# Splitting the softmax normalisation of the attention loop into one half per PSUM sum bank, with semaphores per half

A Trainium2 kernel in raw Bass, reviewed for correctness before it was run.

## The reference

~~~python
import numpy as np
import jax
import jax.numpy as jnp
def _softmax(x, axis=-1):
    return jax.nn.softmax(x, axis=axis)
def _gelu(x):
    return jax.nn.gelu(x, approximate=True)
def _silu(x):
    return jax.nn.silu(x)
def _sigmoid(x):
    return jax.nn.sigmoid(x)
def _layernorm(x, axis=-1, eps=1e-05):
    m = jnp.mean(x, axis=axis, keepdims=True)
    v = jnp.var(x, axis=axis, keepdims=True)
    return (x - m) / jnp.sqrt(v + eps)
def _scatter_add(tgt, idx, src, axis=0):
    return tgt.at[idx].add(src)
def _segment_sum(src, seg, n):
    return jax.ops.segment_sum(src, seg, n)
kernel_name = 'mk_prb_d1_jaxref_r8_5b982f'
def setup_inputs(seed: int=0):
    np.random.seed(seed)
    _w = jnp.asarray
    def _L0_attn_setup():
        import jax, jax.numpy as jnp
        import numpy as np
        B, T, D = (2, 256, 512)
        H = 32
        HKV = 1
        HD = D // H
        key = jax.random.key(seed)
        ks = jax.random.split(key, 9)
        s = lambda fan_in: 1.0 / np.sqrt(fan_in)
        return {'x': jax.random.normal(ks[0], (B, T, D), dtype=jnp.float32), 'wq_w': jax.random.normal(ks[1], (H * HD, D), dtype=jnp.float32) * s(D), 'wq_b': jax.random.normal(ks[2], (H * HD,), dtype=jnp.float32) * 0.02, 'wk_w': jax.random.normal(ks[3], (HKV * HD, D), dtype=jnp.float32) * s(D), 'wk_b': jax.random.normal(ks[4], (HKV * HD,), dtype=jnp.float32) * 0.02, 'wv_w': jax.random.normal(ks[5], (HKV * HD, D), dtype=jnp.float32) * s(D), 'wv_b': jax.random.normal(ks[6], (HKV * HD,), dtype=jnp.float32) * 0.02, 'wo_w': jax.random.normal(ks[7], (D, H * HD), dtype=jnp.float32) * s(H * HD), 'wo_b': jax.random.normal(ks[8], (D,), dtype=jnp.float32) * 0.02}
    _L0_attn_in = _L0_attn_setup()
    def _L0_ffn_setup():
        import jax, jax.numpy as jnp
        import numpy as np
        _TRIPLES = [(1, 2, 3), (1, 4, 5), (1, 7, 6), (2, 4, 6), (2, 5, 7), (3, 4, 7), (3, 6, 5)]
        def _oct_struct():
            S = np.zeros((8, 8, 8), np.float32)
            S[0, 0, 0] = 1.0
            for i in range(1, 8):
                S[0, i, i] = 1.0
                S[i, 0, i] = 1.0
                S[i, i, 0] = -1.0
            for a, b, c in _TRIPLES:
                for x, y, z in ((a, b, c), (b, c, a), (c, a, b)):
                    S[x, y, z] = 1.0
                    S[y, x, z] = -1.0
            return jnp.asarray(S)
        S_OCT = _oct_struct()
        N_EMBD = 512
        HIDDEN = 1366
        def ternary_dequant(W):
            scale = jnp.mean(jnp.abs(W))
            Wq = scale * jnp.clip(jnp.round(W / scale), -1.0, 1.0)
            return W + jax.lax.stop_gradient(Wq - W)
        def oct_ternary_linear(xp, W):
            Wq = ternary_dequant(W)
            M = jnp.einsum('jik,jod->koid', S_OCT, Wq)
            return jnp.einsum('...id,koid->...ko', xp, M)
        key = jax.random.key(seed)
        k1, k2, k3, k4 = jax.random.split(key, 4)
        B, T = (2, 256)
        d8, h8 = (N_EMBD // 8, HIDDEN // 8)
        std_in = 1.0 / np.sqrt(N_EMBD)
        std_h = 1.0 / np.sqrt(HIDDEN)
        return {'x': jax.random.normal(k1, (B, T, N_EMBD), jnp.float32), 'w_gate': jax.random.normal(k2, (8, h8, d8), jnp.float32) * std_in, 'w_up': jax.random.normal(k3, (8, h8, d8), jnp.float32) * std_in, 'w_down': jax.random.normal(k4, (8, d8, h8), jnp.float32) * std_h}
    _L0_ffn_in = _L0_ffn_setup()
    _d = {'L0_attn_x': _L0_attn_in['x'], 'L0_attn_wq_w': _L0_attn_in['wq_w'], 'L0_attn_wq_b': _L0_attn_in['wq_b'], 'L0_attn_wk_w': _L0_attn_in['wk_w'], 'L0_attn_wk_b': _L0_attn_in['wk_b'], 'L0_attn_wv_w': _L0_attn_in['wv_w'], 'L0_attn_wv_b': _L0_attn_in['wv_b'], 'L0_attn_wo_w': _L0_attn_in['wo_w'], 'L0_attn_wo_b': _L0_attn_in['wo_b'], 'L0_ffn_w_gate': _L0_ffn_in['w_gate'], 'L0_ffn_w_up': _L0_ffn_in['w_up'], 'L0_ffn_w_down': _L0_ffn_in['w_down']}
    _x0 = _d['L0_attn_x']
    _d['L0_attn_x'] = jax.random.normal(jax.random.fold_in(jax.random.key(seed), 1), (2, 512, 512), dtype=_x0.dtype)
    del _x0
    return _d
def reference(L0_attn_x, L0_attn_wq_w, L0_attn_wq_b, L0_attn_wk_w, L0_attn_wk_b, L0_attn_wv_w, L0_attn_wv_b, L0_attn_wo_w, L0_attn_wo_b, L0_ffn_w_gate, L0_ffn_w_up, L0_ffn_w_down):
    def _L0_attn_ref(x, wq_w, wq_b, wk_w, wk_b, wv_w, wv_b, wo_w, wo_b):
        import jax, jax.numpy as jnp
        import numpy as np
        B, T, D = (2, 256, 512)
        H = 32
        HKV = 1
        HD = D // H
        b, t, d = x.shape
        q = (x @ wq_w.T + wq_b).reshape(b, t, H, HD)
        k = (x @ wk_w.T + wk_b).reshape(b, t, HKV, HD)
        v = (x @ wv_w.T + wv_b).reshape(b, t, HKV, HD)
        k1 = k[:, :, 0, :]
        v1 = v[:, :, 0, :]
        scores = jnp.einsum('bqhd,bkd->bhqk', q, k1) / jnp.sqrt(jnp.float32(HD))
        causal = jnp.tril(jnp.ones((t, t), dtype=bool))
        scores = jnp.where(causal, scores, -jnp.inf)
        weights = jax.nn.softmax(scores, axis=-1)
        attn = jnp.einsum('bhqk,bkd->bqhd', weights, v1)
        attn = attn.reshape(b, t, H * HD)
        return attn @ wo_w.T + wo_b
    def _L0_ffn_ref(x, w_gate, w_up, w_down):
        import jax, jax.numpy as jnp
        import numpy as np
        _TRIPLES = [(1, 2, 3), (1, 4, 5), (1, 7, 6), (2, 4, 6), (2, 5, 7), (3, 4, 7), (3, 6, 5)]
        def _oct_struct():
            S = np.zeros((8, 8, 8), np.float32)
            S[0, 0, 0] = 1.0
            for i in range(1, 8):
                S[0, i, i] = 1.0
                S[i, 0, i] = 1.0
                S[i, i, 0] = -1.0
            for a, b, c in _TRIPLES:
                for x, y, z in ((a, b, c), (b, c, a), (c, a, b)):
                    S[x, y, z] = 1.0
                    S[y, x, z] = -1.0
            return jnp.asarray(S)
        S_OCT = _oct_struct()
        N_EMBD = 512
        HIDDEN = 1366
        def ternary_dequant(W):
            scale = jnp.mean(jnp.abs(W))
            Wq = scale * jnp.clip(jnp.round(W / scale), -1.0, 1.0)
            return W + jax.lax.stop_gradient(Wq - W)
        def oct_ternary_linear(xp, W):
            Wq = ternary_dequant(W)
            M = jnp.einsum('jik,jod->koid', S_OCT, Wq)
            return jnp.einsum('...id,koid->...ko', xp, M)
        B, T, D = x.shape
        xp = x.reshape(B, T, 8, D // 8)
        gate = oct_ternary_linear(xp, w_gate).reshape(B, T, -1)
        up = oct_ternary_linear(xp, w_up).reshape(B, T, -1)
        h = jax.nn.silu(gate) * up
        hp = h.reshape(B, T, 8, h.shape[-1] // 8)
        out = oct_ternary_linear(hp, w_down).reshape(B, T, D)
        return out
    x = L0_attn_x
    xn = _layernorm(x, axis=-1)
    x = x + _L0_attn_ref(xn, L0_attn_wq_w, L0_attn_wq_b, L0_attn_wk_w, L0_attn_wk_b, L0_attn_wv_w, L0_attn_wv_b, L0_attn_wo_w, L0_attn_wo_b) + _L0_ffn_ref(xn, L0_ffn_w_gate, L0_ffn_w_up, L0_ffn_w_down)
    return x
_drawn_inputs = setup_inputs
def setup_inputs(seed=0):
    import zlib
    import numpy as np
    out = dict(_drawn_inputs(seed))
    spreads = {}
    factors = {'L0_attn_wq_b': 8.0, 'L0_attn_wk_b': 8.0, 'L0_attn_wv_b': 3.051, 'L0_attn_wo_b': 3.055}
    for name, (base, spread) in spreads.items():
        noise = np.random.default_rng([zlib.crc32(name.encode()), seed]).standard_normal(out[name].shape)
        drawn = base * np.exp(spread * noise) if base else spread * noise
        out[name] = jnp.asarray(drawn.astype(out[name].dtype))
    for name, factor in factors.items():
        out[name] = (out[name] * factor).astype(out[name].dtype)
    return out
~~~

## The kernel before

This version passed the check below.

Parts that the change does not touch are left out, as marked.

~~~python
import numpy as np
import concourse.bass as bass
from concourse import mybir
from contextlib import ExitStack
FP32 = mybir.dt.float32
BF16 = mybir.dt.bfloat16
FP16 = mybir.dt.float16
ALU = mybir.AluOpType
ACT = mybir.ActivationFunctionType
AX = mybir.AxisListType
P = 128
B, T, D = 2, 512, 512
TOK = B * T
NT = TOK // P
TT = T // P
DC = D // P
H, HD = 32, 16
VW = 3 * HD + 1
SW = 64
J, OD, HID = 8, D // 8, 170
F = J * HID
MF = -(-F // P)
FL = F - (MF - 1) * P
GH = 4
NG = B * H // GH
GB = NG // B
GW = GH * T
PAIRS = [(0, 0), (0, 1), (0, 2), (1, 0), (1, 1), (2, 0)]
BANDS = len(PAIRS) * HD
ROWS = BANDS + 2
SLOTS = 4
BLOCKS = [(kc, t) for t in range(TT) for kc in range(t + 1)]
NBLK = len(BLOCKS)
UNITS = [(0, (0, 1, 2, 3), 4), (1, (0, 1, 2, 3), 2), (2, (0, 1), 1), (2, (2, 3), 1), (3, (0, 1), 1), (3, (2, 3), 1)]
NU = len(UNITS)
UNIT_AT = {0: 0, 2: 1, 3: 2, 5: 3, 7: 4, 9: 5}
SUMS_AT = [[], [], [(2, 0), (2, 1)], [(2, 2), (2, 3)], [(3, 0)], [(3, 1)], [(3, 2)], [(3, 3), (1, 0)],
           [(1, 1), (1, 2)], [(1, 3), (0, 0), (0, 1), (0, 2), (0, 3)]]
FIRST_SUMS, FIRST_TILE_3, FIRST_LOW_TILES = (min(s for s, sums in enumerate(SUMS_AT) if any(t in tiles for t, _ in sums))
                                             for tiles in ((0, 1, 2, 3), (3,), (0, 1)))
LAST_BLOCK = [max(s for s, (_, u) in enumerate(BLOCKS) if u == t) for t in range(TT)]
MAXIMA_AT = 3
LOW_DVE = (3, 6, 8)
LOW_AFTER = (2, 4, 5)
LOW_POOL = [s for s in range(NBLK) if s not in LOW_DVE]
EPS = 1e-5
XS = 1024.0
HS = 0.125
PS = 1024.0
MASKED = -1e30
def build(nc, x, wqT, wkT, wvT, woT, bq, bk, bv, bo, wg, wu, wd, signs, bands, out):
    ctx = ExitStack()
    with ctx:
        def sb(name, shape, dt=FP32):
            return ctx.enter_context(nc.sbuf_tensor(name, shape, dt))
        def sem(name):
            return ctx.enter_context(nc.semaphore(name))
# ... lines 58 to 121 left out
        ps = ctx.enter_context(nc.psum_tensor("ps", [P, 8, 512], FP32))
        q_dram = nc.dram_tensor("q_parts", [3, D, TOK], BF16, kind="Internal").ap()
        m_dram = nc.dram_tensor("minus_maxima", [NG, 2 * GH * TT, P], BF16, kind="Internal").ap()
# ... lines 125 to 132 left out
        q_ready, q1_ready, qf_ready, qr_ready, q2_ready, q3_ready = (sem("q_ready"), sem("q1_ready"), sem("qf_ready"),
                                                                     sem("qr_ready"), sem("q2_ready"), sem("q3_ready"))
        q_out = [sem("q_out0"), sem("q_out1")]
        k_ready, kf_ready, kchain, v_ready, vsb_ready = (sem("k_ready"), sem("kf_ready"), sem("kchain"), sem("v_ready"),
                                                         sem("vsb_ready"))
        wsum_ready, total_ready, total_read, schain, scales_ready = (sem("wsum_ready"), sem("total_ready"), sem("total_read"),
                                                                     sem("schain"), sem("scales_ready"))
        neg_done, tern_done, built = sem("neg_done"), sem("tern_done"), sem("built")
        gate_ready, up_ready, sig_ready, gated_ready = sem("gate_ready"), sem("up_ready"), sem("sig_ready"), sem("gated_ready")
        hid_ready, hhi_ready, hlo_ready = sem("hid_ready"), sem("hhi_ready"), sem("hlo_ready")
        mdt_ready, mdT_ready, down_ready, down_used = sem("mdt_ready"), sem("mdT_ready"), sem("down_ready"), sem("down_used")
        stack_ld = [sem("stack_ld0"), sem("stack_ld1")]
        mrow_st = [sem("mrow_st0"), sem("mrow_st1")]
        mrow_ld = [sem("mrow_ld0"), sem("mrow_ld1")]
        rows_ready, rows_used, m1_ready, mparts_ready = sem("rows_ready"), sem("rows_used"), sem("m1_ready"), sem("mparts_ready")
        mt_ready, mt_read, cols_ready, exp_ready = sem("mt_ready"), sem("mt_read"), sem("cols_ready"), sem("exp_ready")
        high_ready, low_ready, plow_ready = sem("high_ready"), sem("low_ready"), sem("plow_ready")
        vchain, osum_ready = sem("vchain"), sem("osum_ready")
        sums_ready, rden_ready, normed = sem("sums_ready"), sem("rden_ready"), sem("normed")
        at_ready, attnT_ready, o_ready, y_ready, y_out = (sem("at_ready"), sem("attnT_ready"), sem("o_ready"), sem("y_ready"),
                                                          sem("y_out"))
        block = ctx.enter_context(nc.Block())
        STEPS = [(-1, -1, "m"), (-1, 0, "mr"), (-1, 1, "mre"), (0, 0, "mres"), (0, 1, "mreswp"), "loop",
                 (6, 0, "mreswp"), (6, 1, "reswp"), (6, 2, "eswp"), (6, 3, "swp")]
        LOOPED = (1, 6)
        def group(i, o):
            return 2 * i + o
        @block.sync
        def _(sp):
            x_t = x.rearrange("(n p) d -> p n d", p=P)
            for i in range(2):
                sp.dma_start(x_sb[:, 2 * i:2 * i + 2, :], x_t[:, 2 * i:2 * i + 2, :]).then_inc(x_ld[i], 16)
            sp.dma_start(wq_sb[:], wqT.rearrange("(c p) n -> p c n", p=P)).then_inc(wq_ld, 16)
            for i in range(2, 4):
# ... lines 167 to 177 left out
            def load_stack(i, o):
                g = group(i, o)
                for r, (part, _) in enumerate(PAIRS):
                    sp.dma_start(
                        qstack[r * HD:(r + 1) * HD, bass.ds((g % SLOTS) * GW, GW)].rearrange("d (h t) -> d h t", h=GH),
                        q_dram[part, bass.ds((g % GB) * GH * HD, GH * HD), bass.ds((g // GB) * T, T)]
                        .rearrange("(h d) t -> d h t", d=HD)).then_inc(stack_ld[o % 2], 16)
            def load_maxima(i, o):
                g = group(i, o)
                sp.wait_ge(mt_read, g + 1)
                sp.dma_start(m_dram[bass.ds(g, 1)].squeeze(0), mrows[:, o % 2, :]).then_inc(mrow_st[o % 2], 16)
                sp.wait_ge(mrow_st[o % 2], 16 * (i + o // 2 + 1))
                sp.dma_start(qstack[BANDS:ROWS, bass.ds((g % SLOTS) * GW, GW)],
                             m_dram[bass.ds(g, 1)].squeeze(0).rearrange("(r s) q -> r (s q)", r=2)).then_inc(mrow_ld[o % 2], 16)
            sp.wait_ge(q_out[0], 16 * B * DC // 2)
            sp.wait_ge(q_out[1], 16 * B * DC // 2)
# ... lines 194 to 199 left out
            load_stack(0, 3)
            def step(i, o, what, stack):
                if stack:
                    sp.wait_ge(cols_ready, NBLK * (group(i, o) + 1))
                    load_stack(i, o + 4)
                if "r" in what:
# ... lines 206 to 219 left out
        def _(pool):
# ... lines 221 to 223 left out
            nc.gpsimd.memset(half[:], -0.5).then_inc(filled, 1)
            nc.gpsimd.memset(v_sb[:, :, VW - 1:VW], 1.0).then_inc(filled, 1)
            pool.wait_ge(filled, 8)
            nc.gpsimd.memset(kstack[BANDS:ROWS, :], 1.0).then_inc(filled, 1)
# ... lines 228 to 279 left out
            nc.gpsimd.tensor_tensor(x_sb[:], x_sb[:], bo_sb[:].unsqueeze(1).to_broadcast([P, NT, D]),
                                    ALU.add).then_inc(xb_ready, 1)
            def hidden_low(m, b, rows):
                n = 2 * m + b
# ... lines 284 to 286 left out
                nc.gpsimd.tensor_tensor(hbuf[0:rows, 1, bass.ds(m, 1), cols].squeeze(1), hid[0:rows, b, :],
                                        hbuf[0:rows, 0, bass.ds(m, 1), cols].squeeze(1), ALU.subtract).then_inc(hlo_ready, 1)
            pool.wait_ge(q_out[0], 16 * B * DC // 2)
            pool.wait_ge(q_out[1], 16 * B * DC // 2)
# ... lines 291 to 293 left out
            for b in range(B):
                hidden_low(MF - 1, b, FL)
            def step(i, o, what):
                if "e" not in what:
                    return
# ... lines 299 to 311 left out
        def _(act):
            act.dma_start(wk_sb[:], wkT.rearrange("(c p) n -> p c n", p=P)).then_inc(wkv_ld, 16)
            act.dma_start(wv_sb[:], wvT.rearrange("(c p) n -> p c n", p=P)).then_inc(wkv_ld, 16)
            act.dma_start(bq_sb[:], bq).then_inc(small_ld, 16)
            act.dma_start(bk_sb[:], bk).then_inc(small_ld, 16)
            act.dma_start(bv_sb[:], bv.rearrange("(a n) -> a n", a=1).to_broadcast([P, HD])).then_inc(small_ld, 16)
            act.dma_start(bo_sb[:], bo.rearrange("(a n) -> a n", a=1).to_broadcast([P, D])).then_inc(small_ld, 16)
            act.dma_start(signs_sb[:].rearrange("p a c k -> p (a c k)"), signs).then_inc(small_ld, 16)
            act.dma_start(bands_sb[:], bands).then_inc(small_ld, 16)
            def q_first(u):
                s = u % 2
                act.wait_ge(q_ready, u + 1)
                if u >= 2:
                    act.wait_ge(q_out[s], 16 * (u // 2))
                nc.scalar.activation(qpart[:, 0, s, :], ps[:, 2 + u % DC, :], ACT.Identity,
                                     bias=bq_sb[:, u % DC:u % DC + 1]).then_inc(q1_ready, 1)
            def q_second(u):
                s = u % 2
                act.wait_ge(qr_ready, u + 1)
                nc.scalar.activation(qpart[:, 1, s, :], qr[:, s, :], ACT.Copy).then_inc(q2_ready, 1)
            for b in range(B):
                for n in range(b * TT, (b + 1) * TT):
                    act.wait_ge(xt_ready, n + 1)
                    src = ps[:, n % 2, :].rearrange("p (c q) -> p c q", c=DC)
                    nc.scalar.activation(xnT[:, :, n * P:(n + 1) * P], src, ACT.Copy).then_inc(xnT_ready, 1)
                    nc.scalar.activation(xhi[:, :, n * P:(n + 1) * P], src, ACT.Copy, scale=XS).then_inc(xhi_ready, 1)
                act.wait_ge(small_ld, 16 * 6)
                for m in range(DC):
                    u = b * DC + m
                    q_first(u)
                    if u:
                        q_second(u - 1)
                act.wait_ge(k_ready, b + 1)
                if b:
                    act.wait_ge(kchain, 9 * b)
                nc.scalar.activation(kf, ps[0:BANDS, 6, :], ACT.Identity, bias=bk_sb[:, 0:1]).then_inc(kf_ready, 1)
            q_second(B * DC - 1)
            act.wait_ge(kchain, 9 * B)
            act.wait_ge(scales_ready, 1)
            def hidden(m, b, rows):
                n = 2 * m + b
                cols = slice(b * T, (b + 1) * T)
                act.wait_ge(gate_ready, n + 1)
                nc.scalar.activation(sig[0:rows, b, :], ps[0:rows, 2 * b, :], ACT.Sigmoid,
                                     scale=gscale[0:rows, 0:1]).then_inc(sig_ready, 1)
                act.wait_ge(hid_ready, n + 1)
                nc.scalar.activation(hbuf[0:rows, 0, bass.ds(m, 1), cols].squeeze(1), hid[0:rows, b, :],
                                     ACT.Copy).then_inc(hhi_ready, 1)
# ... lines 360 to 362 left out
            for b in range(B):
                hidden(MF - 1, b, FL)
            for m in range(MF):
                rows = P if m < MF - 1 else FL
                act.wait_ge(mdt_ready, m + 1)
                nc.scalar.activation(mdT[0:rows, m, :], ps[0:rows, 4 + m % 2, 0:D // 2].bitcast(FP16),
                                     ACT.Copy).then_inc(mdT_ready, 1)
            def step(i, o, what):
                if "e" not in what:
                    return
                e, par = group(i, o + 1), (o + 1) % 2
                for s in range(NBLK + 1):
                    if s < NBLK:
                        act.wait_ge(cols_ready, NBLK * e + s + 1)
                        if s == 0 and "w" in what:
                            act.wait_ge(sums_ready, e - 1)
                        if "s" in what:
                            if s in LOW_DVE:
                                act.wait_ge(low_ready, len(LOW_DVE) * (e - 1) + LOW_DVE.index(s) + 1)
                            else:
                                act.wait_ge(plow_ready, len(LOW_POOL) * (e - 1) + LOW_POOL.index(s) + 1)
                        nc.scalar.activation(full[:, s, :], ps[:, 4 + s % 2, :], ACT.Exp,
                                             scale=float(HD) ** -0.5).then_inc(exp_ready, 1)
                    if s:
                        h = s - 1
                        act.wait_ge(exp_ready, NBLK * e + h + 1)
                        nc.scalar.activation(probs[:, par, h, 0, :], full[:, h, :], ACT.Copy).then_inc(high_ready, 1)
            for st in STEPS:
                if st == "loop":
                    with act.Fori(*LOOPED) as i:
                        for o in range(2):
                            step(i, o, "mreswp")
                else:
                    step(*st)
            for t in range(NT):
                act.wait_ge(at_ready, t + 1)
                if t >= 2:
                    act.wait_ge(o_ready, t - 1)
                nc.scalar.activation(attnT[:, t % 2], ps[:, t % 2, :].rearrange("p (c q) -> p c q", c=DC),
                                     ACT.Copy).then_inc(attnT_ready, 1)
        @block.vector
        def _(dve):
            def statistics(b):
# ... lines 406 to 412 left out
                t = slice(b * TT, (b + 1) * TT)
                nc.vector.tensor_scalar(vare[:, t], mv[:, t, 1], EPS, None, ALU.add).then_inc(vare_ready, 1)
            def normalise(b):
                dve.wait_ge(rstd_ready, b + 1)
                for n in range(b * TT, (b + 1) * TT):
                    if b:
                        dve.wait_ge(xt_ready, n - TT + 1)
                    nc.vector.tensor_scalar(xn[:, n % TT, :], x_sb[:, n, :], mv[:, n, 0:1], rstd[:, n:n + 1],
                                            ALU.subtract, ALU.mult).then_inc(xn_ready, 1)
            def x_low(b):
                dve.wait_ge(xnT_ready, (b + 1) * TT)
                dve.wait_ge(xhi_ready, (b + 1) * TT)
                t = slice(b * T, (b + 1) * T)
                for c in range(DC):
                    last = nc.vector.scalar_tensor_tensor(out=xlo[:, c, t], in0=xnT[:, c, t], scalar=XS,
                                                          in1=xhi[:, c, t], op0=ALU.mult, op1=ALU.subtract)
                last.then_inc(xlo_ready, 1)
            def q_full(u):
                s = u % 2
# ... lines 432 to 434 left out
                nc.vector.tensor_scalar(qf[:, s, :], ps[:, 2 + u % DC, :], bq_sb[:, u % DC:u % DC + 1], None,
                                        ALU.add).then_inc(qf_ready, 1)
            vlinks = [0]
            def vlink(ins):
                vlinks[0] += 1
                ins.then_inc(vchain, 1)
                dve.wait_ge(vchain, vlinks[0])
            def v_parts(b):
                dve.wait_ge(v_ready, b + 1)
# ... lines 444 to 449 left out
                nc.vector.tensor_tensor(vp[:, 2], vr[:], vp[:, 1], ALU.subtract).then_inc(vsb_ready, 1)
            def expand(w, kind, dst):
                cols = slice(w * F, (w + 1) * F)
                if w:
# ... lines 454 to 459 left out
                for c in range(DC):
                    for k in range(J):
                        j = (2 * c) ^ k
                        last = nc.vector.tensor_scalar(dst[:, c, k * HID:(k + 1) * HID], tern[:, j * HID:(j + 1) * HID],
                                                       signs_sb[:, kind, c, k:k + 1], None, ALU.mult)
                last.then_inc(built, 1)
            statistics(0)
            normalise(0)
# ... lines 468 to 476 left out
            dve.wait_ge(total_ready, 1)
            nc.vector.tensor_scalar(scale[:], ps[:, 7, 0:3], 1.0 / (2 * F * OD), None, ALU.mult).then_inc(total_read, 1)
            dve.wait_ge(total_read, 1)
            nc.vector.tensor_scalar(thr[:], scale[:], 0.5, None, ALU.mult).then_inc(schain, 1)
            nc.vector.tensor_scalar(nthr[:], scale[:], -0.5, None, ALU.mult).then_inc(schain, 1)
            nc.vector.tensor_scalar(gscale[:], scale[:, 0:1], 1.0 / XS, None, ALU.mult).then_inc(schain, 1)
            nc.vector.tensor_scalar(fprod[:], scale[:, 0:1], scale[:, 1:2], 1.0 / HS, ALU.mult, ALU.mult).then_inc(schain, 1)
            dve.wait_ge(schain, 4)
            nc.vector.tensor_scalar(fscale[:], fprod[:], scale[:, 2:3], None, ALU.mult).then_inc(scales_ready, 1)
            expand(0, 0, mg)
            x_low(0)
# ... lines 488 to 496 left out
            def hidden(m, b, rows, first=False):
                n = 2 * m + b
                dve.wait_ge(sig_ready, n + 1)
                nc.vector.scalar_tensor_tensor(out=gated[0:rows, b, :], in0=ps[0:rows, 2 * b, :], scalar=HS / (XS * XS),
                                               in1=sig[0:rows, b, :], op0=ALU.mult, op1=ALU.mult).then_inc(gated_ready, 1)
                dve.wait_ge(gated_ready, n + 1)
                dve.wait_ge(up_ready, n + 1)
                if not first:
                    dve.wait_ge(hlo_ready, n - 1)
                nc.vector.tensor_tensor(hid[0:rows, b, :], ps[0:rows, 2 * b + 1, :], gated[0:rows, b, :],
                                        ALU.mult).then_inc(hid_ready, 1)
            for b in range(B):
                hidden(0, b, P, first=True)
            expand(2, 1, md)
            with dve.Fori(1, MF - 1) as m:
                for b in range(B):
                    hidden(m, b, P)
            for b in range(B):
                hidden(MF - 1, b, FL)
            dve.wait_ge(xb_ready, 1)
            with dve.Fori(0, NT // 2) as i:
                for o in range(2):
                    dve.wait_ge(down_ready, 2 * i + o + 1)
                    row = x_sb[:, bass.ds(2 * i + o, 1), :].squeeze(1)
                    nc.vector.scalar_tensor_tensor(out=row, in0=ps[:, 6 + o, :], scalar=fscale[:, 0:1], in1=row,
                                                   op0=ALU.mult, op1=ALU.add).then_inc(down_used, 1)
            def attention(i, o):
                g = group(i, o)
                dve.wait_ge(sums_ready, g + 1)
                sums = ps[:, 6:8, :].rearrange("p b (s e) -> p (b s) e", e=SW)
                nc.vector.reciprocal(rden[:].rearrange("p t h -> p (t h)"), sums[:, :, VW - 1]).then_inc(rden_ready, 1)
                nc.vector.tensor_reduce(osum[:].rearrange("p t h d -> p (t h) d"),
                                        sums[:, :, 0:3 * HD].rearrange("p s (r d) -> p s d r", r=3),
                                        axis=AX.X, op=ALU.add).then_inc(osum_ready, 1)
                dve.wait_ge(rden_ready, g + 1)
                dve.wait_ge(osum_ready, g + 1)
                dst = attn[:, bass.ds((g // GB) * TT, TT), bass.ds((g % GB) * GH * HD, GH * HD)]
                nc.vector.tensor_tensor(dst.rearrange("p t (h d) -> p t h d", h=GH), osum[:],
                                        rden[:].unsqueeze(3).to_broadcast([P, TT, GH, HD]), ALU.mult).then_inc(normed, 1)
            def step(i, o, what):
                def maxima(n):
                    if "m" not in what:
                        return
                    g, par = group(i, o + 3), (o + 3) % 2
                    t, heads, per = UNITS[n]
                    keys = (t + 1) * P
                    banks = slice(2 * (n % 2), 2 * (n % 2) + len(heads) // per)
                    dve.wait_ge(rows_ready, NU * g + n + 1)
                    if t < 2:
                        src = ps[:, banks, 0:per * keys].rearrange("p b (h k) -> p (b h) k", h=per)
                    else:
                        src = ps[:, banks, 0:keys]
                    nc.vector.tensor_reduce(negm[:, par, heads[0]:heads[-1] + 1, t], src, axis=AX.X, op=ALU.max,
                                            negate=True).then_inc(rows_used, 1)
                def low(n):
                    if "e" not in what:
                        return
                    e, par, s = group(i, o + 1), (o + 1) % 2, LOW_DVE[n]
                    dve.wait_ge(high_ready, NBLK * e + s + 1)
                    nc.vector.tensor_tensor(probs[:, par, s, 1, :], full[:, s, :], probs[:, par, s, 0, :],
                                            ALU.subtract).then_inc(low_ready, 1)
                def columns():
                    if "r" not in what:
                        return
                    g, par = group(i, o + 2), o % 2
                    dve.wait_ge(mt_ready, g + 1)
                    if "s" in what:
                        dve.wait_ge(mrow_st[par], 16 * (i + o // 2 + 1))
                    nc.vector.tensor_copy(mrows[:, par, :], ps[0:2 * GH * TT, 6, 0:P // 2].bitcast(BF16)).then_inc(mt_read, 1)
                for n in range(NU):
                    maxima(n)
                    if n == 0 and "p" in what:
                        attention(i, o - 1)
                    if n == 2:
                        columns()
                    if n in LOW_AFTER:
                        low(LOW_AFTER.index(n))
                if "m" in what:
                    g, par = group(i, o + 3), (o + 3) % 2
                    dve.wait_ge(rows_used, NU * (g + 1))
                    if "e" in what:
                        dve.wait_ge(mt_ready, g - 1)
                    flat, shift = negm[:, par].rearrange("p h t -> p (h t)"), float(np.log(PS)) * HD ** 0.5
                    nc.vector.tensor_scalar(mparts[:, par, 0, :], flat, shift, None, ALU.add).then_inc(m1_ready, 1)
                    dve.wait_ge(m1_ready, g + 1)
                    nc.vector.scalar_tensor_tensor(out=mparts[:, par, 1, :], in0=flat, scalar=shift, in1=mparts[:, par, 0, :],
                                                   op0=ALU.add, op1=ALU.subtract).then_inc(mparts_ready, 1)
            for st in STEPS:
                if st == "loop":
                    with dve.Fori(*LOOPED) as i:
                        for o in range(2):
                            step(i, o, "mreswp")
                else:
                    step(*st)
            attention(*STEPS[-1][0:2])
            for t in range(NT):
                dve.wait_ge(o_ready, t + 1)
                nc.vector.tensor_tensor(x_sb[:, t, :], ps[:, 2 + t % 2, :], x_sb[:, t, :], ALU.add).then_inc(y_ready, 1)
        @block.tensor
        def _(pe):
            pe.wait_ge(consts, 5)
            def transposes(n):
                pe.wait_ge(xn_ready, n + 1)
                if n >= 2:
                    pe.wait_ge(xnT_ready, n - 1)
                    pe.wait_ge(xhi_ready, n - 1)
                for c in range(DC):
                    last = nc.tensor.transpose(ps[:, n % 2, c * P:(c + 1) * P], xn[:, n % TT, c * P:(c + 1) * P], identf[:])
                last.then_inc(xt_ready, 1)
            def projections(b):
                t = slice(b * T, (b + 1) * T)
                pe.wait_ge(xnT_ready, (b + 1) * TT)
                pe.wait_ge(wq_ld, 16)
                for m in range(DC):
# ... lines 611 to 613 left out
                    for c in range(DC):
                        last = nc.tensor.matmul(ps[:, 2 + m, :], wq_sb[:, c, m * P:(m + 1) * P], xnT[:, c, t],
                                                start=c == 0, stop=c == DC - 1)
                    last.then_inc(q_ready, 1)
                if not b:
                    pe.wait_ge(wsum_ready, 3)
# ... lines 620 to 624 left out
                for c in range(DC):
                    last = nc.tensor.matmul(ps[0:BANDS, 6, :], wk_sb[:, c, :], xnT[:, c, t], start=c == 0, stop=c == DC - 1)
                last.then_inc(k_ready, 1)
                if not b:
                    pe.wait_ge(total_read, 1)
                for i in range(TT):
                    for c in range(DC):
                        last = nc.tensor.matmul(ps[:, 7, i * HD:(i + 1) * HD], xnT[:, c, b * T + i * P:b * T + (i + 1) * P],
                                                wv_sb[:, c, :], start=c == 0, stop=c == DC - 1)
                last.then_inc(v_ready, 1)
            for n in range(TT):
                transposes(n)
# ... lines 637 to 644 left out
            def hidden(m, b, rows, first=False):
# ... lines 646 to 649 left out
                for w, bank, ready in ((mg, 2 * b, gate_ready), (mu, 2 * b + 1, up_ready)):
                    for c in range(DC):
                        for h, xh in enumerate((xhi, xlo)):
                            last = nc.tensor.matmul(ps[0:rows, bank, :], w[:, c, bass.ds(m * P, rows)], xh[:, c, t],
                                                    start=c == 0 and h == 0, stop=c == DC - 1 and h == 1)
                    last.then_inc(ready, 1)
            for b in range(B):
                hidden(0, b, P, first=True)
# ... lines 658 to 663 left out
            for m in range(MF):
# ... lines 665 to 667 left out
                for c in range(DC):
                    last = nc.tensor.transpose(ps[0:rows, 4 + m % 2, c * P // 2:(c + 1) * P // 2].bitcast(FP16),
                                               md[:, c, m * P:m * P + rows], ident16[:])
                last.then_inc(mdt_ready, 1)
            pe.wait_ge(mdT_ready, MF)
            pe.wait_ge(hlo_ready, 2 * MF)
# ... lines 674 to 676 left out
            def down(i, o, first=False):
# ... lines 678 to 680 left out
                for m in range(MF):
                    rows = P if m < MF - 1 else FL
                    for h in range(2):
                        last = nc.tensor.matmul(ps[:, 6 + o, :], hbuf[0:rows, h, m, bass.ds(tile * P, P)], mdT[0:rows, m, :],
                                                start=m == 0 and h == 0, stop=m == MF - 1 and h == 1)
                last.then_inc(down_ready, 1)
            down(0, 0, first=True)
            down(0, 1, first=True)
            with pe.Fori(1, NT // 2) as i:
                for o in range(2):
                    down(i, o)
            pe.wait_ge(down_used, NT)
            pe.wait_ge(kchain, 9 * B)
            def step(i, o, what):
                for s, (kc, t) in enumerate(BLOCKS):
                    if "r" in what and s == MAXIMA_AT:
                        g, par = group(i, o + 2), o % 2
                        pe.wait_ge(mparts_ready, g + 1)
                        if "w" in what:
                            pe.wait_ge(normed, group(i, o))
                        elif "e" in what or g:
                            pe.wait_ge(mt_read, g)
                        nc.tensor.transpose(ps[0:2 * GH * TT, 6, 0:P // 2].bitcast(BF16),
                                            mparts[:, par].rearrange("p a s -> p (a s)"), identb[:]).then_inc(mt_ready, 1)
                    if "m" in what and s in UNIT_AT:
                        g, n = group(i, o + 3), UNIT_AT[s]
                        if s == 0:
                            pe.wait_ge(stack_ld[(o + 3) % 2], 16 * len(PAIRS) * (i + (o + 3) // 2 + 1))
                        if "r" in what or n >= 2:
                            pe.wait_ge(rows_used, NU * g + n - 1)
                        ut, heads, per = UNITS[n]
                        keys = (ut + 1) * P
                        for at in range(len(heads) // per):
                            bank = 2 * (n % 2) + at
                            diag = ps[:, bank, 0:per * keys].rearrange("p (h k) -> p h k", h=per)[:, :, keys - P:keys]
                            nc.tensor.matmul(diag, identb[:], maskq[:].unsqueeze(1).to_broadcast([P, per, P]),
                                             start=True, stop=False, skip_group_check=True)
                            for a in range(per):
                                h = heads[at * per + a]
                                last = nc.tensor.matmul(
# ... lines 721 to 723 left out
                                    start=False, stop=a == per - 1, skip_group_check=True)
                        last.then_inc(rows_ready, 1)
                    if "e" in what:
                        g = group(i, o + 1)
                        if s == 0:
                            pe.wait_ge(mrow_ld[(o + 1) % 2], 16 * (i + (o + 1) // 2 + 1))
                        if "s" in what or s >= 2:
                            pe.wait_ge(exp_ready, NBLK * g + s - 1)
                        qs = qstack[:, bass.ds((g % SLOTS) * GW, GW)].rearrange("r (h q) -> r h q", h=GH)
                        cols = ps[:, 4 + s % 2, :].rearrange("p (h q) -> p h q", h=GH)
                        if kc == t:
                            nc.tensor.matmul(cols, identb[:], maskk[:].unsqueeze(1).to_broadcast([P, GH, P]),
                                             start=True, stop=False)
                        nc.tensor.matmul(cols, kstack[:, bass.ds((g // GB) * T + kc * P, P)], qs[:, :, t * P:(t + 1) * P],
                                         start=kc != t, stop=True).then_inc(cols_ready, 1)
                    if "s" in what:
                        g, par = group(i, o), o % 2
                        if s == FIRST_SUMS and "w" in what:
                            pe.wait_ge(normed, g)
                        for bound, upto in ((FIRST_SUMS, LAST_BLOCK[2]), (FIRST_TILE_3, NBLK - 1)):
                            if s == bound:
                                pe.wait_ge(low_ready, len(LOW_DVE) * g + sum(b <= upto for b in LOW_DVE))
                                pe.wait_ge(plow_ready, len(LOW_POOL) * g + sum(b <= upto for b in LOW_POOL))
                                pe.wait_ge(high_ready, NBLK * g + upto + 1)
                        if s == FIRST_LOW_TILES and "r" in what:
                            pe.wait_ge(mt_read, group(i, o + 3))
                        for qt, h in SUMS_AT[s]:
                            for kt in range(qt + 1):
                                for a in range(2):
                                    last = nc.tensor.matmul(
                                        ps[:, 6 + qt // 2, ((qt % 2) * GH + h) * SW:((qt % 2) * GH + h) * SW + VW],
                                        probs[:, par, BLOCKS.index((kt, qt)), a, h * P:(h + 1) * P],
                                        v_sb[:, bass.ds((g // GB) * TT + kt, 1), :].squeeze(1),
                                        start=kt == 0 and a == 0, stop=kt == qt and a == 1)
                if "s" in what:
                    last.then_inc(sums_ready, 1)
            for st in STEPS:
                if st == "loop":
                    with pe.Fori(*LOOPED) as i:
                        for o in range(2):
                            step(i, o, "mreswp")
                else:
                    step(*st)
            pe.wait_ge(normed, NG)
            pe.wait_ge(rows_used, NU * NG)
            pe.wait_ge(wo_ld, 16)
            def attention_transposes(t):
                if t >= 2:
                    pe.wait_ge(attnT_ready, t - 1)
                for c in range(DC):
                    last = nc.tensor.transpose(ps[:, t % 2, c * P:(c + 1) * P], attn[:, t, c * P:(c + 1) * P], identf[:])
                last.then_inc(at_ready, 1)
            attention_transposes(0)
            for t in range(NT):
                if t + 1 < NT:
                    attention_transposes(t + 1)
                pe.wait_ge(attnT_ready, t + 1)
                if t >= 2:
                    pe.wait_ge(y_ready, t - 1)
                for c in range(DC):
                    last = nc.tensor.matmul(ps[:, 2 + t % 2, :], attnT[:, t % 2, c, :], wo_sb[:, c, :],
                                            start=c == 0, stop=c == DC - 1)
                last.then_inc(o_ready, 1)
def octonion_signs():
    s = np.zeros((J, J, J), np.float32)
# ... lines 789 to 800 left out
def kernel(**inputs):
# ... lines 802 to 816 left out
    arrays = {
        "x": a["attn_x"].reshape(TOK, D),
        "wqT": a["attn_wq_w"].T,
        "wkT": np.tile(a["attn_wk_w"].T, (1, len(PAIRS))),
# ... lines 821 to 823 left out
        "bk": np.tile(a["attn_wk_b"], len(PAIRS)).reshape(BANDS, 1),
# ... lines 825 to 834 left out
    args = [nc.dram_tensor(k, v.shape, mybir.dt.from_np(v.dtype), kind="ExternalInput").ap() for k, v in arrays.items()]
    out = nc.dram_tensor("out", (TOK, D), FP32, kind="ExternalOutput").ap()
# ... lines 837 to 840 left out
~~~

## The change

The change splits `attention` into two halves, one for each PSUM bank of sums: bank 7 (query tiles 2 and 3) and bank 6 (query tiles 0 and 1). Bank 7 is complete at block step 7, so VectorE can normalise it in the same pipeline step, while TensorE is still summing the low tiles into bank 6. `sums_ready`, `osum_ready` and `normed` become pairs, so that each bank is handed over and released by itself. TensorE then waits at the first sums only for the bank 7 half, and for the bank 6 half where it next uses that bank.

~~~diff
--- before.py
+++ after.py
@@ -37,8 +37,9 @@
 SUMS_AT = [[], [], [(2, 0), (2, 1)], [(2, 2), (2, 3)], [(3, 0)], [(3, 1)], [(3, 2)], [(3, 3), (1, 0)],
            [(1, 1), (1, 2)], [(1, 3), (0, 0), (0, 1), (0, 2), (0, 3)]]
 FIRST_SUMS, FIRST_TILE_3, FIRST_LOW_TILES = (min(s for s, sums in enumerate(SUMS_AT) if any(t in tiles for t, _ in sums))
                                              for tiles in ((0, 1, 2, 3), (3,), (0, 1)))
+LAST_SUMS = [[(t, h) for sums in SUMS_AT for t, h in sums if t // 2 == u][-1] for u in range(2)]
 LAST_BLOCK = [max(s for s, (_, u) in enumerate(BLOCKS) if u == t) for t in range(TT)]
 MAXIMA_AT = 3
 LOW_DVE = (3, 6, 8)
 LOW_AFTER = (2, 4, 5)
@@ -146,10 +147,11 @@
         mrow_ld = [sem("mrow_ld0"), sem("mrow_ld1")]
         rows_ready, rows_used, m1_ready, mparts_ready = sem("rows_ready"), sem("rows_used"), sem("m1_ready"), sem("mparts_ready")
         mt_ready, mt_read, cols_ready, exp_ready = sem("mt_ready"), sem("mt_read"), sem("cols_ready"), sem("exp_ready")
         high_ready, low_ready, plow_ready = sem("high_ready"), sem("low_ready"), sem("plow_ready")
-        vchain, osum_ready = sem("vchain"), sem("osum_ready")
-        sums_ready, rden_ready, normed = sem("sums_ready"), sem("rden_ready"), sem("normed")
+        vchain = sem("vchain")
+        rden_ready = sem("rden_ready")
+        sums_ready, osum_ready, normed = ([sem(f"{name}{u}") for u in range(2)] for name in ("sums_ready", "osum_ready", "normed"))
         at_ready, attnT_ready, o_ready, y_ready, y_out = (sem("at_ready"), sem("attnT_ready"), sem("o_ready"), sem("y_ready"),
                                                           sem("y_out"))
         block = ctx.enter_context(nc.Block())
         STEPS = [(-1, -1, "m"), (-1, 0, "mr"), (-1, 1, "mre"), (0, 0, "mres"), (0, 1, "mreswp"), "loop",
@@ -374,9 +376,9 @@
                 for s in range(NBLK + 1):
                     if s < NBLK:
                         act.wait_ge(cols_ready, NBLK * e + s + 1)
                         if s == 0 and "w" in what:
-                            act.wait_ge(sums_ready, e - 1)
+                            act.wait_ge(sums_ready[0], e - 1)
                         if "s" in what:
                             if s in LOW_DVE:
                                 act.wait_ge(low_ready, len(LOW_DVE) * (e - 1) + LOW_DVE.index(s) + 1)
                             else:
@@ -519,21 +521,20 @@
                     dve.wait_ge(down_ready, 2 * i + o + 1)
                     row = x_sb[:, bass.ds(2 * i + o, 1), :].squeeze(1)
                     nc.vector.scalar_tensor_tensor(out=row, in0=ps[:, 6 + o, :], scalar=fscale[:, 0:1], in1=row,
                                                    op0=ALU.mult, op1=ALU.add).then_inc(down_used, 1)
-            def attention(i, o):
-                g = group(i, o)
-                dve.wait_ge(sums_ready, g + 1)
-                sums = ps[:, 6:8, :].rearrange("p b (s e) -> p (b s) e", e=SW)
-                nc.vector.reciprocal(rden[:].rearrange("p t h -> p (t h)"), sums[:, :, VW - 1]).then_inc(rden_ready, 1)
-                nc.vector.tensor_reduce(osum[:].rearrange("p t h d -> p (t h) d"),
+            def attention(i, o, u):
+                g, t = group(i, o), slice(2 * u, 2 * u + 2)
+                dve.wait_ge(sums_ready[u], g + 1)
+                sums = ps[:, 6 + u, :].rearrange("p (s e) -> p s e", e=SW)
+                nc.vector.reciprocal(rden[:, t].rearrange("p t h -> p (t h)"), sums[:, :, VW - 1]).then_inc(rden_ready, 1)
+                nc.vector.tensor_reduce(osum[:, t].rearrange("p t h d -> p (t h) d"),
                                         sums[:, :, 0:3 * HD].rearrange("p s (r d) -> p s d r", r=3),
-                                        axis=AX.X, op=ALU.add).then_inc(osum_ready, 1)
-                dve.wait_ge(rden_ready, g + 1)
-                dve.wait_ge(osum_ready, g + 1)
-                dst = attn[:, bass.ds((g // GB) * TT, TT), bass.ds((g % GB) * GH * HD, GH * HD)]
-                nc.vector.tensor_tensor(dst.rearrange("p t (h d) -> p t h d", h=GH), osum[:],
-                                        rden[:].unsqueeze(3).to_broadcast([P, TT, GH, HD]), ALU.mult).then_inc(normed, 1)
+                                        axis=AX.X, op=ALU.add).then_inc(osum_ready[u], 1)
+                dve.wait_ge(osum_ready[u], g + 1)
+                dst = attn[:, bass.ds((g // GB) * TT + 2 * u, 2), bass.ds((g % GB) * GH * HD, GH * HD)]
+                nc.vector.tensor_tensor(dst.rearrange("p t (h d) -> p t h d", h=GH), osum[:, t],
+                                        rden[:, t].unsqueeze(3).to_broadcast([P, 2, GH, HD]), ALU.mult).then_inc(normed[u], 1)
             def step(i, o, what):
                 def maxima(n):
                     if "m" not in what:
                         return
@@ -565,13 +566,15 @@
                     nc.vector.tensor_copy(mrows[:, par, :], ps[0:2 * GH * TT, 6, 0:P // 2].bitcast(BF16)).then_inc(mt_read, 1)
                 for n in range(NU):
                     maxima(n)
                     if n == 0 and "p" in what:
-                        attention(i, o - 1)
+                        attention(i, o - 1, 0)
                     if n == 2:
                         columns()
                     if n in LOW_AFTER:
                         low(LOW_AFTER.index(n))
+                    if n == 4 and "s" in what:
+                        attention(i, o, 1)
                 if "m" in what:
                     g, par = group(i, o + 3), (o + 3) % 2
                     dve.wait_ge(rows_used, NU * (g + 1))
                     if "e" in what:
@@ -587,9 +590,9 @@
                         for o in range(2):
                             step(i, o, "mreswp")
                 else:
                     step(*st)
-            attention(*STEPS[-1][0:2])
+            attention(*STEPS[-1][0:2], 0)
             for t in range(NT):
                 dve.wait_ge(o_ready, t + 1)
                 nc.vector.tensor_tensor(x_sb[:, t, :], ps[:, 2 + t % 2, :], x_sb[:, t, :], ALU.add).then_inc(y_ready, 1)
         @block.tensor
@@ -696,9 +699,9 @@
                     if "r" in what and s == MAXIMA_AT:
                         g, par = group(i, o + 2), o % 2
                         pe.wait_ge(mparts_ready, g + 1)
                         if "w" in what:
-                            pe.wait_ge(normed, group(i, o))
+                            pe.wait_ge(normed[0], group(i, o))
                         elif "e" in what or g:
                             pe.wait_ge(mt_read, g)
                         nc.tensor.transpose(ps[0:2 * GH * TT, 6, 0:P // 2].bitcast(BF16),
                                             mparts[:, par].rearrange("p a s -> p (a s)"), identb[:]).then_inc(mt_ready, 1)
@@ -738,9 +741,9 @@
                                          start=kc != t, stop=True).then_inc(cols_ready, 1)
                     if "s" in what:
                         g, par = group(i, o), o % 2
                         if s == FIRST_SUMS and "w" in what:
-                            pe.wait_ge(normed, g)
+                            pe.wait_ge(normed[1], g)
                         for bound, upto in ((FIRST_SUMS, LAST_BLOCK[2]), (FIRST_TILE_3, NBLK - 1)):
                             if s == bound:
                                 pe.wait_ge(low_ready, len(LOW_DVE) * g + sum(b <= upto for b in LOW_DVE))
                                 pe.wait_ge(plow_ready, len(LOW_POOL) * g + sum(b <= upto for b in LOW_POOL))
@@ -754,18 +757,19 @@
                                         ps[:, 6 + qt // 2, ((qt % 2) * GH + h) * SW:((qt % 2) * GH + h) * SW + VW],
                                         probs[:, par, BLOCKS.index((kt, qt)), a, h * P:(h + 1) * P],
                                         v_sb[:, bass.ds((g // GB) * TT + kt, 1), :].squeeze(1),
                                         start=kt == 0 and a == 0, stop=kt == qt and a == 1)
-                if "s" in what:
-                    last.then_inc(sums_ready, 1)
+                            if (qt, h) in LAST_SUMS:
+                                last.then_inc(sums_ready[qt // 2], 1)
             for st in STEPS:
                 if st == "loop":
                     with pe.Fori(*LOOPED) as i:
                         for o in range(2):
                             step(i, o, "mreswp")
                 else:
                     step(*st)
-            pe.wait_ge(normed, NG)
+            pe.wait_ge(normed[0], NG)
+            pe.wait_ge(normed[1], NG)
             pe.wait_ge(rows_used, NU * NG)
             pe.wait_ge(wo_ld, 16)
             def attention_transposes(t):
                 if t >= 2:
~~~

## The check

The check is the build for the chip, then a run in the instruction-level simulator with its race detector on. The run must end, and the outputs must be finite and agree with the reference within bounds. The ways it can end:

A. it passes
B. a data race: two accesses to the same memory (SBUF, PSUM or DRAM) that nothing orders, a PSUM bank conflict among them
C. a semaphore race: a wait that different increments can meet, or an increment or clear that is not ordered with a wait and can change what the wait sees
D. deadlock or hang: instructions wait on each other for ever, whether the build finds the cycle, the simulator stops, or the run times out
E. NaN or inf turns up in an output or on the way
F. wrong values: finite, but they differ from the reference by more than the check allows
G. a read of memory that was never written or still holds another tile's data, or an access out of bounds
H. the build refuses the kernel: no space, an operand or instruction that the hardware rules do not allow, or a check of the builder such as low-precision accumulation
I. the chip stops the program with an error

## The review, before the run

**Counts.** `LAST_SUMS` evaluates to `[(0, 3), (3, 3)]`. So `sums_ready[1]` rises at s = 7 and `sums_ready[0]` at s = 9, once per group, 16 each. `attention(i, o, 1)` runs in every step with "s": 2 + 10 + 4 = 16. `attention(i, o - 1, 0)` runs in every step with "p": 1 + 10 + 4 = 15, and the call after the loop makes 16. The final waits on `NG` are met.

**Deadlock.** `attention(i, o, 1)` sits after `maxima(4)` and `low(1)`, and needs PE to finish `(3, 3)` at s = 7. To get there PE needs `rows_used` at 6g+3, `mt_read` from `columns()` at n = 2, and exp block 5. DVE and ACT produce all of these earlier. `low(1)` needs high block 6, hence exp 7 and the cols matmul of s = 7, which PE issues before that step's sums. No cycle.

**rden.** The wait on `rden_ready` is gone. The wait on `osum_ready[u]` covers a later instruction of the same in-order engine, and the kernel relies on that elsewhere (`last.then_inc(xlo_ready, 1)`). The Trainium skill's VectorE page says an unsynchronised same-engine read of a fresh result can be stale, but here the remaining wait stands between the two.

**Shapes.** `ps[:, 6 + u, :]` gives [128, 8, 64]. Column 48 of each slot is the denominator. The `rden`, `osum` and `attn` halves match at [P, 2, 4, 16]. Only written columns are read.

**ACT.** `sums_ready[0]` at e-1 marks the end of all sums of group e-2, because the `(0, 3)` matmul is the last one. The `probs` buffers are safe.

**Bank 7.** PE's first sums at s = 2 wait on `pe.wait_ge(normed[1], g)`. `attention(i, o - 1, 1)` raised that count in the previous DVE step. Safe.

**Bank 6.** This is the place that deserves the least trust. The old `pe.wait_ge(normed, g)` at `FIRST_SUMS` covered both banks in every step with "w". It now covers only bank 7. The sole remaining wait on `normed[0]` in the steps is `pe.wait_ge(normed[0], group(i, o))`, which is inside `if "r" in what and s == MAXIMA_AT`. The loop and steps (6,0) and (6,1) have "r". The drain steps `(6, 2, "eswp")` and `(6, 3, "swp")` do not.

Take (6,2), g = 14.
- DVE runs `attention(6, 1, 0)` after n = 0. It waits for `sums_ready[0]` ≥ 14, then the reciprocal and the reduce read all eight slots of bank 6.
- PE, having raised `sums_ready[0]` to 14 itself, goes on. At s = 7 it writes `(1, 0)` into bank 6, columns 256 to 304.
- That is exactly the slot the reduce reads at 256–303 and the reciprocal at 304.

The PE waits before that write, checked in turn:
- `normed[1]` ≥ 14 comes from DVE step (6,1), before the read.
- `low_ready` up to 45 is group 14's low parts, also DVE step (6,1).
- `plow_ready` and `high_ready` for group 14 come from Pool and ACT.
- `exp_ready` up to 156 comes from ACT. Apart from those on its own `exp_ready`, ACT's waits are on `sums_ready[0]`, `cols_ready` and the low parts of group 14.
- `mt_read` at `FIRST_LOW_TILES` also needs "r", and is skipped.

Pool's hidden lines cannot supply the edge through `normed` or `sums_ready`: both are now lists and Pool was not edited. Nothing PE waits on comes after DVE's read. Step (6,3) repeats it with g = 15, with not even the exp waits.

In time DVE probably finishes first, since PE has 56 small matmuls for tiles 2 and 3 before it touches bank 6. Values would then likely be right, but a detector that follows semaphores sees an unordered PSUM read and write. The skill's PSUM page also makes two engines on one bank and quadrant an error, so separate columns would not help.

**Semaphore races.** Each new semaphore is incremented by one engine in program order. Safe.

**Numerics.** The arithmetic is the same, only split. Safe.

Chances: A 8%, B 85%, C 2%, D 2%, E 0.5%, F 1%, G 0.5%, H 0.5%, I 0.5%.
Forecast: B

## The result

The version failed with a data race.

~~~text
PsumBankConflict: PSUM bank conflict (core 0): PE WRITE(ps) and the earlier DVE READ(ps) both use PSUM bank 6, partitions 0-31, and nothing orders them: the earlier instruction is DVE instruction #487 and engine PE is only synchronized with DVE instructions through #485. Two engines may not access one 2048-byte PSUM bank within the same 32-partition quadrant at the same time, reads included and whether or not their bytes overlap (here partitions 0-127 on DVE and 0-127 on PE): the bank is one single-ported RAM per partition and the hardware does not arbitrate. On trn2 the NEFF runs to completion and NRT reports TRAINIUM_NC_ERROR_TYPE_PSUM_COLLISION (NRT_EXEC_COMPLETED_WITH_ERR, code 1004), a colliding read can return corrupted data and a colliding Activation or DVE write is mostly dropped; measured for every pairing of a PE write, an Activation read or write and a DVE read or write in one block, clean across quadrants and across banks. Order the two with a semaphore wait, or put them on different banks. (neuron-cc's scheduler fences such pairs, in a pass concourse does not run; Tile serializes the accesses to each PSUM bank.)
Prior Instruction I-2092 : DVE TensorReduce out=[dt.float32@osum_set:[[256, 128], [1, 128]]] in=[dt.float32@ps_set+3072:[[4096, 128], [64, 8], [1, 16], [16, 3]]] op=AluOpType.add axis=AxisListType.X  update:S[osum_ready0]++1
Current Instruction I-4459 :  PE Matmult out=[dt.float32@ps_set+3328:[[4096, 128], [1, 49]]] in=[dt.bfloat16@v_sb_set+196:[[392, 128], [1, 49]], dt.float16@hbuf_set+1024:[[22528, 128], [1, 128]]] start_tensor_calc=True stop_tensor_calc=False tile_size=(128, 128) tile_position=(0, 0) 
~~~

## The repair

A later version passed the same check. Against the failing version:

~~~diff
--- before.py
+++ after.py
@@ -744,18 +744,20 @@
                         if s == FIRST_SUMS and "w" in what:
                             pe.wait_ge(normed[1], g)
                         for bound, upto in ((FIRST_SUMS, LAST_BLOCK[2]), (FIRST_TILE_3, NBLK - 1)):
                             if s == bound:
                                 pe.wait_ge(low_ready, len(LOW_DVE) * g + sum(b <= upto for b in LOW_DVE))
                                 pe.wait_ge(plow_ready, len(LOW_POOL) * g + sum(b <= upto for b in LOW_POOL))
                                 pe.wait_ge(high_ready, NBLK * g + upto + 1)
                         if s == FIRST_LOW_TILES and "r" in what:
                             pe.wait_ge(mt_read, group(i, o + 3))
+                        elif s == FIRST_LOW_TILES:
+                            pe.wait_ge(normed[0], g)
                         for qt, h in SUMS_AT[s]:
                             for kt in range(qt + 1):
                                 for a in range(2):
                                     last = nc.tensor.matmul(
                                         ps[:, 6 + qt // 2, ((qt % 2) * GH + h) * SW:((qt % 2) * GH + h) * SW + VW],
                                         probs[:, par, BLOCKS.index((kt, qt)), a, h * P:(h + 1) * P],
                                         v_sb[:, bass.ds((g // GB) * TT + kt, 1), :].squeeze(1),
                                         start=kt == 0 and a == 0, stop=kt == qt and a == 1)
                             if (qt, h) in LAST_SUMS:
~~~

## Why

**The fault.** Bank 6 lost its general release. Before the change, one `normed` count covered both banks, and `if s == FIRST_SUMS and "w" in what:` with `pe.wait_ge(normed, g)` ran in every step with "w". The change turned that line into `pe.wait_ge(normed[1], g)`, which covers bank 7 only. The one wait in the steps on bank 6's own half, `pe.wait_ge(normed[0], group(i, o))`, sits under `if "r" in what and s == MAXIMA_AT:`. The wait on `mt_read` at `FIRST_LOW_TILES` also requires "r". The drain steps `(6, 2, "eswp")` and `(6, 3, "swp")` have no "r", so PE takes neither wait there.

**Order of events, step (6, 2), g = 14.** PE finishes group 13 with `(0, 3)` and raises `sums_ready[0]` to 14. DVE then starts `attention(6, 1, 0)`, whose reciprocal and reduce read bank 6. PE continues with its own step and at s = 7 issues `(1, 0)` into bank 6. Its latest DVE-related waits are `normed[1]` at 14 and `low_ready` at 3·14 + 3 = 45. DVE met both in step (6, 1), before the read. The waits on ACT and Pool that the listing shows lead to no later DVE instruction.

**The message.** The read is at `ps_set+3072`, which is 6·512, with eight slots of step 64. The write is at `ps_set+3328`, which is 3072 + 4·64, the slot of `(1, 0)`, with 49 columns. The reader raises `osum_ready0`, so it is the half with u = 0. The V operand at 196 = 4·49 is tile 4, so g lies in 8 to 15. The probabilities offset 1024 fits block 1 with `par` = 0 if that view starts at the base of its buffer, so g is even. Of the two unguarded steps, only (6, 2) then fits.

The instruction numbers fit too, if waits are not counted. The third `low` of step (6, 1) would be #485, the reciprocal #486 and the reduce #487. The message does not show which instructions #485 and #486 are.

**The repair.** It adds `elif s == FIRST_LOW_TILES:` with `pe.wait_ge(normed[0], g)`. In (6, 2) this waits for 14, which `attention(6, 1, 0)` reaches with its multiply. That multiply is issued after both reads, and DVE issues it only after waiting on `osum_ready[0]`. In (6, 3) it waits for 15 in the same way.

The `elif` affects only steps with "s" and without "r", and these two are the only ones. Steps with "r" keep `mt_read` at `group(i, o + 3)`. DVE raises that count in `columns()` at n = 2, after the bank 6 half at n = 0, so they were already ordered.

The wait cannot form a cycle. In DVE's order `attention(i, o - 1, 0)` comes first in the drain step and needs only `sums_ready[0]` from PE's previous step. The repair is a true ordering edge, not a way of hiding the conflict from the checker, and the later version passed.

The hunk's context lines on `normed[1]`, `low_ready`, `plow_ready` and `high_ready` are unchanged and have no part in the cure.

**Not settled.** No run shows how close in time the two accesses came, nor whether the outputs of the failing version would have been right. That (6, 3) leaves the same pair unordered follows from the code; no message shows it.

## On a chip

Yes if the two accesses overlap: the Trainium skill's PSUM page says that a TensorE write and a VectorE read on one bank and quadrant raise a collision error and that the read can return wrong data. A write that came before the read would also replace sums not yet normalised. Whether they would meet in time is not shown; PE has 56 matmuls for tiles 2 and 3 to issue before it reaches bank 6.

## The review in hindsight

The review named the fault and the letter. The deciding step was to read the guard together with its condition and then go through `STEPS` for entries without "r": "The drain steps `(6, 2, "eswp")` and `(6, 3, "swp")` do not."

It then went through PE's waits in (6, 2), with numbers for three of them: `normed[1]` at 14, `low_ready` at 45, `exp_ready` at 156. It found that none of those it listed depends on anything after DVE's read. It left out `mrow_ld` at s = 0; that load follows `mt_read`, which DVE last raises in step (6, 1), so the conclusion stands. It also named the slot, columns 256 to 304, which is the 49-column write at `ps_set+3328` in the message.

It did not let the probable timing decide. It noted that DVE would likely finish first and still forecast a race, because no semaphore ordered the two. Apart from the wait left out of the list, no flaw shows in the steps that led to the forecast.

## What to carry to other kernels

When one semaphore that covered two buffers is split in two, list each old wait and check that on every path that reached it both halves are still waited for, or that the half waited for is raised by a later compute instruction of the same engine, which covers the other. If a surviving wait sits under a step flag, run through the prologue and drain steps that lack the flag, since the steady loop can be fully ordered while the drain is not. For PSUM, order by bank and quadrant: a long gap in time or different columns is not an ordering.
